# A change to a kernel

A Trainium2 kernel in raw Bass. Each change is traced through the code before it is run; then its result is given, and at the end why.

## The inputs

The reference program's inputs, by name, type and shape:

~~~text
x: float32 [2, 1024, 256]
ctx_1024: float32 [2, 154, 256]
mask_1x1xSxS2_bk1: bool [1, 1, 1024, 154]
L0_xattn_Wq: float32 [256, 1024]
L0_xattn_bq: float32 [1024]
L0_xattn_Wk: float32 [256, 1024]
L0_xattn_bk: float32 [1024]
L0_xattn_Wv: float32 [256, 1024]
L0_xattn_bv: float32 [1024]
L0_xattn_Wo: float32 [1024, 256]
L0_xattn_bo: float32 [256]
L0_ffn_norm_g: float32 [256]
L0_ffn_norm_b: float32 [256]
L0_ffn_slot_g: float32 [256]
L0_ffn_slot_b: float32 [256]
L0_ffn_scale: float32 [1]
L0_ffn_slot_embeds: float32 [16, 64, 256]
L0_ffn_Wg: float32 [16, 256, 512]
L0_ffn_bg: float32 [16, 512]
L0_ffn_Wu: float32 [16, 256, 512]
L0_ffn_bu: float32 [16, 512]
L0_ffn_Wd: float32 [16, 512, 256]
L0_ffn_bd: float32 [16, 256]
~~~

## The kernel

This version passes the check below. Parts that the changes do not touch are left out, as marked.

~~~python
from contextlib import ExitStack
import concourse.bass as bass
from concourse import mybir
P = 128
F32 = mybir.dt.float32
F32R = mybir.dt.float32r
BF16 = mybir.dt.bfloat16
U8 = mybir.dt.uint8
ALU = mybir.AluOpType
ACT = mybir.ActivationFunctionType
AX = mybir.AxisListType.X
EPS = 1e-5
MASKED = -1e30
FAR = 3e38
NS, NT, NA = 3, 2, 3
WK, WV, WQ, WO = range(4)
LOW_DVE = ((WK, 0), (WK, 1), (WQ, 0))
PROLOGUE = [
    ("cT", 0), ("zeros", 0), ("warm", 4), ("zeros", 1), ("split", WK, 0), ("LN", 0), ("cT", 1), ("bk",),
    ("split", WQ, 0), ("K", 0), ("XN", 0), ("warm", 4), ("K", 1), ("xT", 0, 0), ("xT", 0, 1), ("mask",),
    ("split", WK, 1), ("Q", 0, 0), ("K", 2), ("zeros", 3), ("split", WV, 0),
]
EARLY = {
# ... lines 24 to 38 left out
STEP = "R1 S00 S01 PV0 T0 LN R0 PV1 Q0 XN S10 Q1 T2 S11 T1 xT0 Y0 xT1 Y1"
LATER_DVE = {
# ... lines 41 to 44 left out
LATER_ACT = {
# ... lines 46 to 49 left out
LATER_POOL = {
    "R1": 1, "SA": -0.5, "S10": -1, "T1": 5, "Q0": 1, "SB": -2, ("zeros", 0): -3, "PV1": 3, "Q1": 1, "XN": -3,
    "xT1": -0.5, "T0": 2, "Y1": -2,
}
N2_AT = 19
A_LATE = 2
FIRST_LOW_DVE = ((0, 1), (0, 2), (1, 0), (1, 1))
FIRST_AT = {10: [('B', 0)], 11: [('W', 0, 1)], 12: [('B', 1), ('W', 0, 0)], 14: [('W', 0, 2), ('W', 1, 2)]}
SLOTS_TAIL = [
    ("W", 1, 0), ("sT", 15), ("GU", 0), ("W", 1, 1),
]
SLOTS_HEAD = [
    ("H", 0), ("MX", 1, 0), ("H", 1), ("D", 0), ("MX", 1, 1), ("MB", 1, 0),
]
LATER_SLOTS_ACT = {
    "GU": 3.5, ("E", 0): 4, ("E", 1): 4, ("E", 2): 4, "W": -2, "A": -1,
}
LATER_SLOTS_DVE = {
    "GU": 3.5, "L": 1, "A": 4, ("C", 0): 4, "N2": 2,
}
LATER_SLOTS_POOL = {
    "E": 1.5, ("C", 1): -1, ("W", 1, 2): -4,
}
LATER_EXPERTS_ACT = {
    "C": 2, "GU": 1, ("C", 1): 1,
}
LATER_EXPERTS_DVE = {
    "HT": -2, "GU": -1,
}
STORE_LAG = 3
PASSES = ((0, 0), (1, 0), (0, 1))
LEFT_LAST = ((0, 0), (0, 1), (1, 0))
# ... lines 82 to 86 left out
        now, nxt, last, before = n < steps, n + 1 < steps, 1 <= n <= steps, n >= 2
        norm, result = q == 1 and g + 1 < groups, q == 1 and g >= 1
        parts = {"Q0": [("Q", n + 1, 0)] * nxt, "Q1": [("Q", n + 1, 1)] * nxt,
                 "S00": [("S", n, 0, 0)] * now, "S01": [("S", n, 0, 1)] * now,
                 "S10": [("S", n, 1, 0)] * now, "S11": [("S", n, 1, 1)] * now,
                 "R0": [("R", n, 0)] * now, "R1": [("R", n - 1, 1)] * last,
                 "T0": [("T", n - 1, 0)] * last, "T1": [("T", n - 1, 1)] * last, "T2": [("T", n - 1, 2)] * last,
                 "PV0": [("PV", n - 2, 0)] * before, "PV1": [("PV", n - 2, 1)] * before,
# ... lines 95 to 101 left out
def part(ev):
    return {"S": lambda: f"S{ev[2]}{ev[3]}", "T": lambda: f"T{ev[2]}", "Q": lambda: f"Q{ev[2]}",
            "PV": lambda: f"PV{ev[2]}", "R": lambda: f"R{ev[2]}", "Y": lambda: f"Y{ev[2]}",
            "xT": lambda: f"xT{ev[2]}"}.get(ev[0], lambda: ev[0])()
def later(order, by):
    at = [i + by.get(ev, by.get(part(ev), by.get(ev[0], 0))) for i, ev in enumerate(order)]
    return [order[i] for i in sorted(range(len(order)), key=lambda i: (at[i], i))]
def in_order(order, *numbers):
    for no in numbers:
        kept = [no[ev] for ev in order if ev in no]
        assert kept == sorted(kept), "an engine's events leave the order of the counts that it raises"
def program(nc, io):
# ... lines 114 to 120 left out
    B, N, D = x.shape
    SK = ctx.shape[1]
    DM = Wq.shape[1]
    DH = 64
    E, SLOTS, _ = slot_embeds.shape
    F = Wg.shape[2]
    KD = D // P
    TILES = B * N // P
    TB = N // P
    GROUPS = TILES // 2
    PAIRS = DM // P
    QUADS = PAIRS // 2
    TAIL = SK - P
    PK = 2 * SK
    T4 = 4 * TAIL
    ES = E * SLOTS
    ST = ES // P
    FT = F // P
    DN = D + 2
# ... lines 140 to 142 left out
    for ev in attention_schedule(GROUPS, QUADS):
# ... lines 144 to 151 left out
    for k, ev in enumerate(norms):
# ... lines 153 to 157 left out
    first = [ev for ev in prologue + attention if ev[0] in ("K", "V")]
    assert sorted(first) == sorted([("K", p) for p in range(PAIRS)] + [
        ("V", b, c, t) for b in range(B) for c in range(2) for t in range(2)])
    LAST_K, LAST_V = [[ev for ev in first if ev[0] == kind][-1] for kind in ("K", "V")]
    logits = []
    for i in range(TILES):
        logits += [("x2T", i + 1)] * (i + 1 < TILES) + [("N2", i + 3)] * (i + 3 < TILES) + [("L", i)]
        logits += [("A", i)] * (i < TILES - A_LATE)
        logits += {TB: [("MX", 0, 0)], TB + 2: [("MB", 0, 0), ("MX", 0, 1)], TB + 4: [("MB", 0, 1)],
                   TB + 5: [("E", 0)], TB + 6: [("E", 1)], TB + 7: [("E", 2)]}.get(i, [])
    slots = list(SLOTS_HEAD)
    for n in range(B * ST):
        slots += [("H", n + 2)] * (n + 2 < B * ST) + [("E", n + 3)] * (n + 3 < B * ST) + [("D", n + 1)] * (n + 1 < B * ST)
        slots += [("A", TILES - A_LATE + n)] * (n < A_LATE)
        slots += [("MB", 1, 1)] * (n == 0) + [("sT", n)] * (n + 1 < B * ST) + FIRST_AT.get(n, [])
    slots += SLOTS_TAIL
    experts = []
    for e in range(E):
        experts += [("GU", e + 1)] * (e + 1 < E) + [("HT", e)] + [("EO", e - 1)] * (e >= 1)
    experts.remove(("EO", E - 2))
    experts.remove(("HT", E - 1))
    experts += [("C", 0), ("C", 1), ("HT", E - 1), ("EO", E - 2), ("CT", 0, 0), ("CT", 0, 1), ("EO", E - 1)]
    pieces = [ev[1:] for ev in slots if ev[0] == "W"]
    assert sorted(pieces) == [(e, w) for e in range(2) for w in range(3)]
    for kind, e, *_ in [("GU", 0)] + experts:
        if e + 2 < E and kind == "GU":
            pieces += [(e + 2, 0), (e + 2, 1)]
        elif e + 2 < E and kind == "EO":
            pieces += [(e + 2, 2)]
    piece_no = {piece: i for i, piece in enumerate(pieces)}
    combine = []
    for i in range(TILES):
        combine += [("CT", i + 1, 0), ("CT", i + 1, 1)] * (i + 1 < TILES) + [("C", i + 2)] * (i + 2 < TILES)
        combine += [("CO", i)]
    acc_no, t_no, s_no, high_no, v_no, tail_no = {}, {}, {}, {}, {}, {}
    for ev in prologue + attention + logits + slots + experts + combine:
        if ev[0] in ("cT", "K", "V", "xT", "Q", "PV", "Y", "seT", "x2T", "MX", "MB", "D", "sT", "HT", "EO", "CO"):
# ... lines 195 to 201 left out
        if ev[0] in ("cT", "K", "xT", "Q", "PV", "seT", "x2T", "sT", "HT"):
# ... lines 203 to 211 left out
    def sb(stack, name, shape, dt=F32):
        return stack.enter_context(nc.sbuf_tensor(name, shape, dt))
    def halves(stack, name, shape):
        return [sb(stack, name + "_high", shape, F32R), sb(stack, name + "_low", shape, F32R)]
    def weight_halves(stack, name, shape):
        high = sb(stack, name + "_high", shape, F32R)
        at = -(-nc.sbuf_base // 32) * 32
        low = sb(stack, name + "_low", shape, F32R)
        return [high, low, nc.alloc_sbuf_tensor_at(name + "_raw", shape, F32, offset=at)]
    def sem(name):
        return top.enter_context(nc.semaphore(name))
# ... lines 223 to 232 left out
    neg_amax = sb(top, "neg_amax", [P, TILES])
# ... lines 234 to 239 left out
    def small(name, half, at, shape, dt=F32):
        return nc.alloc_sbuf_tensor_at(name, shape, dt, offset=room + 4 * (half * PAIRS * PK + at))
# ... lines 242 to 282 left out
    sT = halves(ffn, "sT", [P, KD, E, B, SLOTS])
    lg = ExitStack()
    lsb = sb(lg, "lsb", [P, TILES, ES])
# ... lines 286 to 290 left out
    colmax = sb(lg, "colmax", [P, B, ES])
# ... lines 292 to 308 left out
    disp_f = [small("disp_f0", 0, 0, [P, TB, P]), small("disp_f1", 0, TB * P, [P, TB, P]),
              colmax[:, 0].rearrange("p (t n) -> p t n", t=TB)]
    disp0 = [small("disp0_high", 1, 0, [P, TB, P], F32R), small("disp0_low", 1, TB * P, [P, TB, P], F32R)]
    disp = [[disp0[s][:]] + [wkq[s][:, k].rearrange("p (t n) -> p t n", t=TB) for k in range(2)] for s in range(2)]
    ex = ExitStack()
    RAW = 6
    w_raw = sb(ex, "w_raw", [P, RAW, 1024])
    BW = 2 * F + D
    b_row = sb(ex, "b_row", [P, BW], F32R)
    gate = sb(ex, "gate", [P, F])
    outb = gate[:].rearrange("p (s d) -> p s d", s=2)
    eo = halves(ex, "eo", [P, B, ST, D])
    w_gu = [nc.alloc_sbuf_tensor_at("w_gu_" + half, [P, 2, 2, KD, F], F32R, offset=at)
            for half, at in zip(("high", "low"), x2_at)]
    b_raw = nc.alloc_sbuf_tensor_at("b_raw", [E, BW], F32, offset=colmax_at + 4 * ES)
    sb(ex, "under_weights", [P, (colmax_at - nc.sbuf_base) // 4])
    hT = halves(ex, "hT", [P, 2, FT, P])
    lraw = sb(ex, "lraw", [P, 3, ES])
    ex.close()
    w_d = [w[:, :, :].rearrange("p r (f d) -> p r f d", f=FT) for w in wkq]
    b_pick = small("b_pick", 0, 2 * TB * P, [P, E], F32R)
    hid = small("hid", 0, 0, [P, 2, F])
    cb = ExitStack()
    combT = halves(cb, "combT", [P, 2, ST, P])
    cb.close()
    ffn.close()
    assert NS + NT + NA == 8 and NA <= 4
    ps = top.enter_context(nc.psum_tensor("ps", [P, 8, 512], F32))
    def acc(no):
        return ps[:, NS + NT + no % NA, :]
    d_ctx, d_bk, d_x, d_x_rest, d_small, d_bo, d_mask, d_gain, d_se = (sem(s) for s in (
        "d_ctx", "d_bk", "d_x", "d_x_rest", "d_small", "d_bo", "d_mask", "d_gain", "d_se"))
    d_w = [[sem(f"d_w{w}_first"), sem(f"d_w{w}_second")] for w in ("k", "v", "q", "o")]
    d_raw = [sem(f"d_raw{i}") for i in range(RAW)]
    d_bias = sem("d_bias")
    d_lst = sem("d_lst")
    d_lld = [sem(f"d_lld{i}") for i in range(3)]
# ... lines 346 to 348 left out
    acc_full, acc_high, acc_free = sem("acc_full"), sem("acc_high"), sem("acc_free")
# ... lines 350 to 361 left out
    l_full, l_ready, amax_ready, colmax_ready = sem("l_full"), sem("l_ready"), sem("amax_ready"), sem("colmax_ready")
    diag_ready = sem("diag_ready")
    d_shift, d_exp, d_high, d_low = (sem(s) for s in ("d_shift", "d_exp", "d_high", "d_low"))
    w_high, gate_low, up_low, down_low, b_high, b_low = (sem(s) for s in (
        "w_high", "gate_low", "up_low", "down_low", "b_high", "b_low"))
    first_low = [[sem(f"first_low{e}{w}") for w in range(3)] for e in range(2)]
    gu_full, gate_ready, hid_ready = sem("gu_full"), sem("gate_ready"), sem("hid_ready")
    c_ready, ct_full, ct_high, ct_low, out_ready = (sem(s) for s in (
        "c_ready", "ct_full", "ct_high", "ct_low", "out_ready"))
    ATT_END = acc_no[("Y", GROUPS - 1, 1)] + 1
    SLOTS_END = acc_no[("sT", B * ST - 1)] + 1
    def wait_used(eng, ev):
        eng.wait_ge(acc_free, acc_no[ev] + 1)
    def wait_high(eng, ev):
        eng.wait_ge(acc_high, high_no[ev] + 1)
    def wait_done(eng, ev):
        eng.wait_ge(acc_full, acc_no[ev] + 1)
    def low_made(e, w):
        return (first_low[e][w], 1) if e < 2 else ((gate_low, up_low, down_low)[w], e - 1)
    def weight_piece(e, w):
        return [(w_gu[s][:, e % 2, w] if w < 2 else w_d[s][:, e % 2]) for s in range(2)]
    def weight_half(i, c):
        parts = [wk, wvo, wkq, wvo][i]
        if parts is wvo:
            parts = [w[:, :].rearrange("p (k n) -> p k n", k=KD) for w in parts]
        return [w[:, :, c * 512:(c + 1) * 512] for w in parts]
    def key_blocks(p, src):
        keys = src[:, 0:B * SK].rearrange("p (b s) -> p b s", b=B)
        return [(slice(0, DH), slice(0, SK), keys[0:DH]), (slice(DH, P), slice(SK, PK), keys[DH:P])]
    def keys_over(eng):
        wait_done(eng, LAST_K)
        eng.wait_ge(mask_ready, 1)
    def values_over(eng):
        wait_done(eng, LAST_V)
        eng.wait_ge(v_low, 2 * B)
    block = top.enter_context(nc.Block())
    @block.sync
    def _(sp):
# ... lines 400 to 402 left out
        def load_half(i, c):
            sp.dma_start(weight_half(i, c)[2], weights[i][:, :, c * 512:(c + 1) * 512]).then_inc(d_w[i][c], 16)
# ... lines 405 to 416 left out
        sp.dma_start(bo_b[:], bo.unsqueeze(0).to_broadcast([P, D])).then_inc(d_bo, 16)
        sp.dma_start(x1[:, 2:TILES], x_t[:, 2:TILES]).then_inc(d_x_rest, 16)
        sp.dma_start(gain[:], norm_g.unsqueeze(0).to_broadcast([P, D])).then_inc(d_gain, 16)
        sp.dma_start(shift[:], norm_b.unsqueeze(0).to_broadcast([P, D])).then_inc(d_gain, 16)
# ... lines 421 to 426 left out
        sp.dma_start(sc_b[:], scale.unsqueeze(0).to_broadcast([P, 1])).then_inc(d_se, 16)
        l_t = logits_dram.rearrange("(t p) s -> p t s", p=P)
        for i in range(TILES):
            sp.wait_ge(l_ready, i + 1)
            sp.dma_start(l_t[:, i], lsb[:, i]).then_inc(d_lst, 16)
        sp.wait_ge(d_shift, ST)
        sp.wait_ge(colmax_ready, TB)
        sp.wait_ge(amax_ready, TB)
        wait_done(sp, ("MX", 1, 1))
        sp.wait_ge(d_lst, 16 * TILES)
        for bias, at in ((bg, 0), (bu, F), (bd, 2 * F)):
            sp.dma_start(b_raw[:, at:at + bias.shape[1]], bias).then_inc(d_bias, 16)
        for i, (e, w) in enumerate(pieces):
            if i >= RAW:
                sp.wait_ge(w_high, i - RAW + 1)
                e0, w0 = pieces[i - RAW]
                sp.wait_ge(*low_made(e0, w0))
            view = (Wg, Wu, Wd)[w][e].rearrange("(k p) n -> p k n", p=P)
            sp.dma_start(w_raw[:, i % RAW].rearrange("p (k n) -> p k n", k=view.shape[1]), view)\
                .then_inc(d_raw[i % RAW], 16)
        out_t = out.rearrange("b (t p) d -> p (b t) d", p=P)
        sp.wait_ge(acc_free, SLOTS_END)
        sp.wait_ge(b_low, 1)
        for i in range(TILES + STORE_LAG):
            if i < TILES:
                if i >= 3:
                    sp.wait_ge(ct_full, 2 * (i - 2))
                sp.dma_start(lraw[:, i % 3], l_t[:, i]).then_inc(d_lld[i % 3], 16)
            if i >= STORE_LAG:
                o = i - STORE_LAG
                sp.wait_ge(out_ready, o + 1)
                sp.dma_start(out_t[:, o], outb[:, o % 2]).then_inc(d_out[o % 2], 16)
        for s in d_out:
            sp.wait_ge(s, 16 * TILES // 2)
    @block.gpsimd
    def _(pool):
        steps = [0]
        def link(ins):
            steps[0] += 1
            ins.then_inc(pool_step, 1)
            pool.wait_ge(pool_step, steps[0])
# ... lines 468 to 471 left out
        def step(ev):
# ... lines 473 to 537 left out
            elif ev[0] == "x2T":
                i = ev[1]
                pool.wait_ge(x2_high, i + 1)
                pool.tensor_tensor(x2[1][:, i, 0:D], x2f[:, i % 3], x2[0][:, i, 0:D], ALU.subtract).then_inc(x2_low, 1)
            elif ev[0] == "E":
                n = ev[1]
                b, t = divmod(n, ST)
                wait_used(pool, ("MB", b, 1))
                if n < 3:
                    wait_done(pool, ("MX", 0, 1))
                    wait_used(pool, ("seT", ST - 1))
                else:
                    pool.wait_ge(d_low, n - 2)
                pool.tensor_tensor(disp_f[n % 3][:], lsb[:, b * TB:(b + 1) * TB, t * P:(t + 1) * P],
                                   nb_b[:, b, t * P:(t + 1) * P].unsqueeze(1).to_broadcast([P, TB, P]), ALU.add)\
                    .then_inc(d_shift, 1)
            elif ev[0] == "W" and ev[1:] not in FIRST_LOW_DVE:
                weight_low(ev[1], ev[2])
        def weight_low(e, w):
            i = piece_no[e, w]
            pool.wait_ge(w_high, i + 1)
            high, low = weight_piece(e, w)
            pool.tensor_tensor(low, w_raw[:, i % RAW].rearrange("p (k n) -> p k n", k=KD if w == 0 else FT), high,
                               ALU.subtract).then_inc(low_made(e, w)[0], 1)
        for ev in order_pool + later(logits + slots, LATER_SLOTS_POOL):
            step(ev)
# ... lines 564 to 567 left out
    def _(act):
        def high_half(ev, dst, src, bias=0.0):
            wait_done(act, ev)
            act.activation(dst, src, ACT.Identity, bias=bias).then_inc(acc_high, 1)
        def split_weights(i, c):
            if i != WO or c == 0:
                act.wait_ge(d_w[i][c], 16)
            if i == WO:
                wait_done(act, LAST_V)
            high, _, raw = weight_half(i, c)
            act.activation(high, raw, ACT.Identity, scale=DH ** -0.5 if i == WK else 1.0).then_inc(split_high[i], 1)
        def weights_high(e, w):
            i = piece_no[e, w]
            act.wait_ge(d_raw[i % RAW], 16 * (i // RAW + 1))
            if e >= 2:
                act.wait_ge(gu_full, e - 1) if w < 2 else wait_done(act, ("EO", e - 2))
            else:
                wait_done(act, ("D", (B * ST - 3 if w == 2 else ST - 1) if e == 0 else B * ST - (2 if w == 2 else 1)))
            act.copy(weight_piece(e, w)[0],
                     w_raw[:, i % RAW].rearrange("p (k n) -> p k n", k=KD if w < 2 else FT)).then_inc(w_high, 1)
        def step(ev):
            no = acc_no.get(ev)
# ... lines 590 to 607 left out
            elif ev[0] == "VH":
                _, b, c = ev
                wait_used(act, ("V", b, c, 1))
                act.copy(vt[0][:, b, 2 * c:2 * c + 2, :], v_f[:]).then_inc(vt_high, 1)
            elif ev[0] == "xT":
                high_half(ev, xT[0][:, ev[2]], acc(no)[:, 0:2 * P])
# ... lines 614 to 649 left out
            elif ev[0] == "x2T":
                i = ev[1]
                high_half(ev, x2T[0][:, i % 2], acc(no)[:, 0:2 * P].rearrange("p (k s) -> p k s", k=KD))
                if i == 0:
                    act.wait_ge(acc_free, ATT_END)
                act.copy(x2[0][:, i, 0:D], x2f[:, i % 3]).then_inc(x2_high, 1)
            elif ev[0] == "L":
                i = ev[1]
                act.wait_ge(l_full, i + 1)
                act.copy(lsb[:, i].rearrange("p (c n) -> p c n", c=2), ps[:, 2 * (i % 2):2 * (i % 2) + 2, :])\
                    .then_inc(l_ready, 1)
            elif ev[0] == "E":
                n = ev[1]
                act.wait_ge(d_shift, n + 1)
                act.activation(disp_f[n % 3][:], disp_f[n % 3][:], ACT.Exp).then_inc(d_exp, 1)
            elif ev[0] == "H":
                n = ev[1]
                if n >= 3:
                    wait_done(act, ("D", n - 3))
                elif n == 0:
                    act.wait_ge(x2_low, TILES)
                else:
                    act.wait_ge(l_full, TILES)
                act.wait_ge(d_exp, n + 1)
                act.copy(disp[0][n % 3], disp_f[n % 3][:]).then_inc(d_high, 1)
            elif ev[0] == "sT":
                b, t = divmod(ev[1], ST)
                wait_done(act, ev)
# ... lines 678 to 683 left out
            elif ev == ("B", 1):
                act.wait_ge(d_bias, 48)
                act.wait_ge(const_dve, 3)
                act.copy(b_row[0:E], b_raw[:]).then_inc(b_high, 1)
            elif ev[0] == "GU":
                e = ev[1]
                act.wait_ge(gu_full, e + 1)
                if e >= 1:
                    act.wait_ge(hid_ready, e)
                act.activation(gate[:], ps[:, 2 * (e % 2), :], ACT.Gelu).then_inc(gate_ready, 1)
                if e + 2 < E:
                    weights_high(e + 2, 0)
                    weights_high(e + 2, 1)
            elif ev[0] == "HT":
                e = ev[1]
                high_half(ev, hT[0][:, e % 2].rearrange("p f s -> p (f s)"), acc(no))
            elif ev[0] == "EO" and ev[1] + 2 < E:
                weights_high(ev[1] + 2, 2)
            elif ev[0] == "C":
                i = ev[1]
                act.wait_ge(d_lld[i % 3], 16 * (i // 3 + 1))
                act.activation(lraw[:, i % 3], lraw[:, i % 3], ACT.Exp, bias=neg_amax[:, i:i + 1],
                               accum_out=csum[:, i:i + 1]).then_inc(c_ready, 1)
            elif ev[0] == "CT":
                _, i, c = ev
                k = 2 * i + c
                act.wait_ge(ct_full, k + 1)
                if k == 0:
                    for w in range(3):
                        act.wait_ge(*low_made(E - 1, w))
                    act.wait_ge(w_high, 3 * E)
                if i >= 2:
                    wait_done(act, ("CO", i - 2))
                act.copy(combT[0][:, i % 2, 4 * c:4 * c + 4].rearrange("p t n -> p (t n)"), ps[:, k % 4, :])\
                    .then_inc(ct_high, 1)
        for ev in order_act + later(logits + slots, LATER_SLOTS_ACT):
            step(ev)
        for ev in later(experts, LATER_EXPERTS_ACT) + combine:
            step(ev)
    @block.vector
    def _(dve):
        steps = [0]
        def link(ins):
            steps[0] += 1
            ins.then_inc(dve_step, 1)
            dve.wait_ge(dve_step, steps[0])
        def low_half(ev, dst, src, high, bias=None):
            dve.wait_ge(acc_high, high_no[ev] + 1)
            if bias is None:
                dve.tensor_tensor(dst, src, high, ALU.subtract).then_inc(acc_free, 1)
            else:
                dve.scalar_tensor_tensor(out=dst, in0=src, scalar=bias, in1=high, op0=ALU.add, op1=ALU.subtract)\
                    .then_inc(acc_free, 1)
        dve.memset(eps[:], EPS)
        dve.memset(mhalf[:], -0.5)
        dve.memset(ones[:], 1.0).then_inc(const_dve, 1)
        def weight_low(e, w):
            i = piece_no[e, w]
            high, low = weight_piece(e, w)
            dve.wait_ge(w_high, i + 1)
            dve.tensor_tensor(low, w_raw[:, i % RAW].rearrange("p (k n) -> p k n", k=KD if w < 2 else FT), high,
                              ALU.subtract).then_inc(low_made(e, w)[0], 1)
# ... lines 746 to 748 left out
        def step(ev):
# ... lines 750 to 906 left out
            elif ev[0] == "N2":
# ... lines 908 to 913 left out
                dve.tensor_scalar(x2f[:, i % 3], x1[:, i], mv2[:, i, 0:1], rstd2[:, i:i + 1],
                                  ALU.subtract, ALU.mult).then_inc(x2_centered, 1)
            elif ev[0] == "x2T":
                i = ev[1]
                if i == 1:
                    dve.wait_ge(acc_free, ATT_END)
                    dve.memset(x2[0][:, :, D:D + 1].bitcast(F32), 1.0)
                    dve.memset(x2[0][:, :, D + 1:DN].bitcast(F32), 0.0)
                    dve.memset(x2[1][:, :, D:DN].bitcast(F32), 0.0).then_inc(const_dve, 1)
                low_half(ev, x2T[1][:, i % 2], acc(no)[:, 0:2 * P].rearrange("p (k s) -> p k s", k=KD), x2T[0][:, i % 2])
            elif ev[0] == "L":
                i = ev[1]
                dve.wait_ge(l_ready, i + 1)
                b = i // TB
                if i % TB:
                    dve.wait_ge(colmax_ready, i)
                first = lsb[:, i] if i % TB == 0 else colmax[:, b]
                dve.tensor_tensor(colmax[:, b], first, lsb[:, i], ALU.max).then_inc(colmax_ready, 1)
            elif ev[0] == "A":
                i = ev[1]
                dve.tensor_reduce(neg_amax[:, i:i + 1], lsb[:, i], AX, ALU.max, negate=True).then_inc(amax_ready, 1)
            elif ev[0] == "MX":
                _, b, c = ev
                wait_done(dve, ev)
                if (b, c) != (0, 0):
                    wait_done(dve, ("MB", (2 * b + c - 1) // 2, (c + 1) % 2))
                part_nb = nb[:, 4 * c:4 * c + 4]
                dve.tensor_reduce(part_nb, acc(no).rearrange("p (t n) -> p t n", t=4), AX, ALU.max, negate=True)\
                    .then_inc(acc_free, 1)
                wait_used(dve, ev)
                dve.tensor_tensor(diag[:], ident[:].unsqueeze(1).to_broadcast([P, 4, P]),
                                  part_nb.unsqueeze(2).to_broadcast([P, 4, P]), ALU.mult).then_inc(diag_ready, 1)
            elif ev[0] == "MB":
                _, b, c = ev
                wait_done(dve, ev)
                dve.tensor_copy(nb_b[:, b, c * 512:(c + 1) * 512], acc(no)).then_inc(acc_free, 1)
            elif ev[0] == "H":
                n = ev[1]
                dve.wait_ge(d_high, n + 1)
                if n == 0:
                    dve.wait_ge(l_full, TILES)
                dve.tensor_tensor(disp[1][n % 3], disp_f[n % 3][:], disp[0][n % 3], ALU.subtract).then_inc(d_low, 1)
            elif ev[0] == "D":
                n = ev[1]
                wait_done(dve, ev)
                if n >= 2:
                    wait_done(dve, ("sT", n - 2))
                link(dve.reciprocal(den[:, n % 2:n % 2 + 1], acc(no)[:, D:D + 1]))
                dve.tensor_scalar(slot_f[:, n % 2], acc(no)[:, 0:D], den[:, n % 2:n % 2 + 1], None, ALU.mult)\
                    .then_inc(acc_free, 1)
            elif ev[0] == "sT":
                b, t = divmod(ev[1], ST)
                dve.wait_ge(acc_high, high_no[ev] + 1)
                for k in range(KD):
                    at = (slice(None), k, slice(2 * t, 2 * t + 2), b)
                    ins = dve.tensor_tensor(sT[1][at], acc(no)[:, k * P:(k + 1) * P].rearrange("p (e s) -> p e s", e=2),
                                            sT[0][at], ALU.subtract)
                ins.then_inc(acc_free, 1)
            elif ev[0] == "W" and ev[1:] in FIRST_LOW_DVE:
                weight_low(ev[1], ev[2])
            elif ev == ("B", 0):
                dve.wait_ge(d_shift, ST)
                dve.wait_ge(d_lst, 16 * TILES)
                dve.memset(b_row[:].bitcast(F32), 0.0)
                dve.tensor_tensor(b_pick[:], ident[:, 0:E], ident[:, 32:32 + E], ALU.add).then_inc(const_dve, 1)
            elif ev == ("B", 1):
                dve.wait_ge(const_dve, 3)
                dve.wait_ge(b_high, 1)
                dve.tensor_tensor(b_row[32:32 + E], b_raw[:], b_row[0:E], ALU.subtract).then_inc(b_low, 1)
            elif ev[0] == "GU":
                e = ev[1]
                dve.wait_ge(gate_ready, e + 1)
                if e >= 2:
                    wait_done(dve, ("HT", e - 2))
                dve.tensor_tensor(hid[:, e % 2], ps[:, 2 * (e % 2) + 1, :], gate[:], ALU.mult)\
                    .then_inc(hid_ready, 1)
                if e + 2 < E:
                    weight_low(e + 2, 1)
# ... lines 992 to 995 left out
            elif ev[0] == "EO":
# ... lines 997 to 1002 left out
                for b, at in enumerate(places):
                    ins = dve.tensor_tensor(eo[1][at], acc(no)[64 * b:64 * b + 64, 0:D], eo[0][at], ALU.subtract)
                ins.then_inc(acc_free, 1)
            elif ev[0] == "C":
                i = ev[1]
# ... lines 1008 to 1010 left out
            elif ev[0] == "CT":
# ... lines 1012 to 1015 left out
                dve.tensor_tensor(combT[1][at].rearrange("p t n -> p (t n)"), ps[:, k % 4, :],
                                  combT[0][at].rearrange("p t n -> p (t n)"), ALU.subtract).then_inc(ct_low, 1)
            elif ev[0] == "CO":
                i = ev[1]
# ... lines 1020 to 1026 left out
                dve.wait_ge(out_ready, i + 1)
                dve.engine_nop().then_inc(acc_free, 1)
        for ev in order_dve + later(logits + slots, LATER_SLOTS_DVE):
            step(ev)
        for ev in later(experts, LATER_EXPERTS_DVE) + combine:
            step(ev)
    @block.tensor
    def _(pe):
        def bank(ev):
            no = acc_no[ev]
            if no >= NA:
                pe.wait_ge(acc_free, no - NA + 1)
            return acc(no)
        pe.wait_ge(const_pool, 1)
        def step(ev):
            if ev[0] == "warm":
                for _ in range(ev[1]):
                    pe.matmul(ps[:, 0, :], ident16[:], ident16[:].unsqueeze(1).to_broadcast([P, 4, P]),
# ... lines 1045 to 1185 left out
            elif ev[0] == "L":
                i = ev[1]
                wait_used(pe, ("x2T", i))
                if i >= 2:
                    pe.wait_ge(l_ready, i - 1)
                elif i == 0:
                    pe.wait_ge(s_min, len(s_no))
                    pe.wait_ge(t_free, len(t_no))
# ... lines 1194 to 1201 left out
            elif ev[0] == "MX":
                _, b, c = ev
                dst = bank(ev)
                pe.wait_ge(colmax_ready, TB * (b + 1))
                for t in range(4):
                    ins = pe.transpose(dst[:, t * P:(t + 1) * P], colmax[:, b, (4 * c + t) * P:(4 * c + t + 1) * P],
# ... lines 1208 to 1215 left out
            elif ev[0] == "D":
                n = ev[1]
                b = n // ST
                dst = bank(ev)
                pe.wait_ge(d_low, n + 1)
                if n == 0:
                    pe.wait_ge(x2_low, TILES)
                    pe.wait_ge(const_dve, 2)
                for r, (s, m) in enumerate(PASSES):
# ... lines 1225 to 1235 left out
            elif ev[0] == "GU":
                e = ev[1]
                if e >= 2:
                    pe.wait_ge(hid_ready, e - 1)
                if e % 2 == 0:
                    wait_used(pe, ("sT", ST + e // 2))
                if e == 0:
                    pe.wait_ge(l_ready, TILES)
                banks = [ps[:, 2 * (e % 2) + w, :] for w in range(2)]
                for w, dst in enumerate(banks):
                    pe.wait_ge(w_high, piece_no[e, w] + 1)
                    for r, (s, m) in enumerate(PASSES):
                        if m == 1:
                            pe.wait_ge(*low_made(e, w))
                        for k in range(KD):
                            pe.matmul(dst, sT[s][:, k, e].rearrange("p b s -> p (b s)"), w_gu[m][:, e % 2, w, k],
                                      start=(r == 0 and k == 0), stop=False)
                if e == 0:
                    pe.wait_ge(b_low, 1)
                for w, dst in enumerate(banks):
                    ins = pe.matmul(dst, b_pick[:, e:e + 1].to_broadcast([P, P]), b_row[:, w * F:(w + 1) * F], start=False, stop=True)
                ins.then_inc(gu_full, 1)
            elif ev[0] == "HT":
                e = ev[1]
                dst = bank(ev)
                pe.wait_ge(hid_ready, e + 1)
                for f in range(FT):
                    ins = pe.transpose(dst[:, f * P:(f + 1) * P], hid[:, e % 2, f * P:(f + 1) * P], ident[:])
                ins.then_inc(acc_full, 1)
            elif ev[0] == "EO":
                e = ev[1]
                dst = bank(ev)
                wait_used(pe, ("HT", e))
                pe.wait_ge(*low_made(e, 2))
                pe.matmul(dst[:, 0:D], b_pick[:, e:e + 1].to_broadcast([P, P]), b_row[:, 2 * F:BW], start=True, stop=False)
                for r, (s, m) in enumerate(PASSES):
                    for f in range(FT):
                        ins = pe.matmul(dst[:, 0:D], hT[s][:, e % 2, f], w_d[m][:, e % 2, f],
                                        start=False, stop=(r == 2 and f == FT - 1))
                ins.then_inc(acc_full, 1)
            elif ev[0] == "CT":
# ... lines 1277 to 1279 left out
                if k >= 4:
                    pe.wait_ge(ct_low, k - 3)
                else:
                    pe.wait_ge(hid_ready, E)
                for t in range(4):
                    ins = pe.transpose(ps[:, k % 4, t * P:(t + 1) * P], lraw[:, i % 3, (4 * c + t) * P:(4 * c + t + 1) * P],
                                       ident[:])
                ins.then_inc(ct_full, 1)
            elif ev[0] == "CO":
                i = ev[1]
                b = i // TB
                dst = bank(ev)
                pe.wait_ge(ct_low, 2 * i + 2)
                wait_used(pe, ("EO", E - 1))
                for r, (s, m) in enumerate(PASSES):
                    for t in range(ST):
                        ins = pe.matmul(dst[:, 0:D], combT[s][:, i % 2, t], eo[m][:, b, t],
                                        start=(r == 0 and t == 0), stop=(r == 2 and t == ST - 1))
                ins.then_inc(acc_full, 1)
        for ev in prologue + attention + logits + slots + experts + combine:
            step(ev)
    top.close()
_INS = ['x', 'ctx_1024', 'mask_1x1xSxS2_bk1', 'L0_xattn_Wq', 'L0_xattn_bq', 'L0_xattn_Wk', 'L0_xattn_bk',
# ... lines 1303 to 1305 left out
def kernel(**inputs):
# ... lines 1307 to 1312 left out
    for name in _INS:
        a = _np.ascontiguousarray(inputs[name])
        arrays[f"in_{name}_dram"] = a
        io[name] = nc.dram_tensor(f"in_{name}_dram", a.shape, _mybir.dt.from_np(a.dtype), kind="ExternalInput").ap()
    shape = inputs["x"].shape
    slots = inputs["L0_ffn_slot_embeds"].shape
    io["out"] = nc.dram_tensor("out_0_dram", shape, _mybir.dt.float32, kind="ExternalOutput").ap()
    io["logits"] = nc.dram_tensor("logits_dram", (shape[0] * shape[1], slots[0] * slots[1]),
# ... lines 1321 to 1325 left out
~~~

## The check

Each version is built for the chip and then run in the instruction-level simulator with its race detector on. The run must end, and the outputs must be finite and agree with the reference within bounds. A version can fail by a data race, a semaphore race, a deadlock, NaN or inf, wrong values, a read of memory that it has not written, or a refusal by the build. The simulator fills memory that was never written with NaN and refuses most reads of bytes that still belong to an earlier tile.

## Change 1, to the kernel above

~~~diff
--- before.py
+++ after.py
@@ -53,28 +53,32 @@
 }
 N2_AT = 19
 A_LATE = 2
-FIRST_LOW_DVE = ((0, 1), (0, 2), (1, 0), (1, 1))
-FIRST_AT = {10: [('B', 0)], 11: [('W', 0, 1)], 12: [('B', 1), ('W', 0, 0)], 14: [('W', 0, 2), ('W', 1, 2)]}
+FIRST_LOW_DVE = ((0, 2), (1, 0))
+FIRST_AT = {9: [('C', 0)], 10: [('C', 1)], 11: [('C', 2)], 12: [('W', 0, 0)], 13: [('B', 0), ('W', 0, 1)], 14: [('W', 0, 2), ('B', 1), ('W', 1, 2)]}
 SLOTS_TAIL = [
-    ("W", 1, 0), ("sT", 15), ("GU", 0), ("W", 1, 1),
+    ("sT", 15), ("GU", 0), ("W", 1, 0), ("W", 1, 1),
+]
+EXPERTS_TAIL = [
+    ("HT", 14), ("EO", 13), ("CT", 0, 0), ("HT", 15), ("CT", 0, 1), ("EO", 14), ("EO", 15), ("COa", 0),
 ]
 SLOTS_HEAD = [
     ("H", 0), ("MX", 1, 0), ("H", 1), ("D", 0), ("MX", 1, 1), ("MB", 1, 0),
 ]
+LOGITS_AT = {8: [('MX', 0, 0)], 10: [('MB', 0, 0), ('MX', 0, 1)], 12: [('MB', 0, 1)], 13: [('E', 0)], 14: [('E', 1)], 15: [('E', 2)]}
 LATER_SLOTS_ACT = {
-    "GU": 3.5, ("E", 0): 4, ("E", 1): 4, ("E", 2): 4, "W": -2, "A": -1,
+    "GU": 3.5, ("E", 0): 4, ("E", 1): 4, ("E", 2): 7, "sT": 2,
 }
 LATER_SLOTS_DVE = {
-    "GU": 3.5, "L": 1, "A": 4, ("C", 0): 4, "N2": 2,
+    "GU": 3.5, "L": 1, "A": 4, "E": 1, ("C", 2): 0.5,
 }
 LATER_SLOTS_POOL = {
-    "E": 1.5, ("C", 1): -1, ("W", 1, 2): -4,
+    "E": 1.5, ("C", 0): 1, ("L", 14): -4, ("L", 13): 0.5, "L": 0.5, ("C", 1): 2, ("E", 8): 3.5,
 }
 LATER_EXPERTS_ACT = {
-    "C": 2, "GU": 1, ("C", 1): 1,
+    "C": 2, ("EO", 14): -0.5,
 }
 LATER_EXPERTS_DVE = {
-    "HT": -2, "GU": -1,
+    "HT": -2, "GU": -1, "C": -0.5,
 }
 STORE_LAG = 3
 PASSES = ((0, 0), (1, 0), (0, 1))
@@ -163,8 +167,7 @@
     for i in range(TILES):
         logits += [("x2T", i + 1)] * (i + 1 < TILES) + [("N2", i + 3)] * (i + 3 < TILES) + [("L", i)]
         logits += [("A", i)] * (i < TILES - A_LATE)
-        logits += {TB: [("MX", 0, 0)], TB + 2: [("MB", 0, 0), ("MX", 0, 1)], TB + 4: [("MB", 0, 1)],
-                   TB + 5: [("E", 0)], TB + 6: [("E", 1)], TB + 7: [("E", 2)]}.get(i, [])
+        logits += LOGITS_AT.get(i, [])
     slots = list(SLOTS_HEAD)
     for n in range(B * ST):
         slots += [("H", n + 2)] * (n + 2 < B * ST) + [("E", n + 3)] * (n + 3 < B * ST) + [("D", n + 1)] * (n + 1 < B * ST)
@@ -172,22 +175,23 @@
         slots += [("MB", 1, 1)] * (n == 0) + [("sT", n)] * (n + 1 < B * ST) + FIRST_AT.get(n, [])
     slots += SLOTS_TAIL
     experts = []
-    for e in range(E):
-        experts += [("GU", e + 1)] * (e + 1 < E) + [("HT", e)] + [("EO", e - 1)] * (e >= 1)
-    experts.remove(("EO", E - 2))
-    experts.remove(("HT", E - 1))
-    experts += [("C", 0), ("C", 1), ("HT", E - 1), ("EO", E - 2), ("CT", 0, 0), ("CT", 0, 1), ("EO", E - 1)]
+    for e in range(E - 2):
+        experts += [("GU", e + 1), ("HT", e)] + [("EO", e - 1)] * (e >= 1)
+    experts += [("GU", E - 1)] + EXPERTS_TAIL
     pieces = [ev[1:] for ev in slots if ev[0] == "W"]
     assert sorted(pieces) == [(e, w) for e in range(2) for w in range(3)]
     for kind, e, *_ in [("GU", 0)] + experts:
         if e + 2 < E and kind == "GU":
             pieces += [(e + 2, 0), (e + 2, 1)]
-        elif e + 2 < E and kind == "EO":
+        elif kind == "GU" and e + 2 == E:
+            pieces += [(E - 1, 2)]
+        elif e + 3 < E and kind == "EO":
             pieces += [(e + 2, 2)]
     piece_no = {piece: i for i, piece in enumerate(pieces)}
+    low_no = {(e, w): sum(1 for e0, w0 in pieces[:i + 1] if w0 == w and e0 >= 2) for i, (e, w) in enumerate(pieces)}
     combine = []
     for i in range(TILES):
-        combine += [("CT", i + 1, 0), ("CT", i + 1, 1)] * (i + 1 < TILES) + [("C", i + 2)] * (i + 2 < TILES)
+        combine += [("CT", i + 1, 0), ("CT", i + 1, 1)] * (i + 1 < TILES) + [("C", i + 2)] * (1 <= i < TILES - 2)
         combine += [("CO", i)]
     acc_no, t_no, s_no, high_no, v_no, tail_no = {}, {}, {}, {}, {}, {}
     for ev in prologue + attention + logits + slots + experts + combine:
@@ -312,30 +316,33 @@
     disp = [[disp0[s][:]] + [wkq[s][:, k].rearrange("p (t n) -> p t n", t=TB) for k in range(2)] for s in range(2)]
     ex = ExitStack()
     RAW = 6
+    lraw = sb(ex, "lraw", [P, 3, ES])
+    raw_at = -(-nc.sbuf_base // 32) * 32
     w_raw = sb(ex, "w_raw", [P, RAW, 1024])
     BW = 2 * F + D
     b_row = sb(ex, "b_row", [P, BW], F32R)
     gate = sb(ex, "gate", [P, F])
     outb = gate[:].rearrange("p (s d) -> p s d", s=2)
-    eo = halves(ex, "eo", [P, B, ST, D])
+    eo = [sb(ex, "eo_high", [P, B, ST, D], F32R)]
     w_gu = [nc.alloc_sbuf_tensor_at("w_gu_" + half, [P, 2, 2, KD, F], F32R, offset=at)
             for half, at in zip(("high", "low"), x2_at)]
     b_raw = nc.alloc_sbuf_tensor_at("b_raw", [E, BW], F32, offset=colmax_at + 4 * ES)
     sb(ex, "under_weights", [P, (colmax_at - nc.sbuf_base) // 4])
-    hT = halves(ex, "hT", [P, 2, FT, P])
-    lraw = sb(ex, "lraw", [P, 3, ES])
+    eo.append(sb(ex, "eo_low", [P, B, ST, D], F32R))
     ex.close()
     w_d = [w[:, :, :].rearrange("p r (f d) -> p r f d", f=FT) for w in wkq]
     b_pick = small("b_pick", 0, 2 * TB * P, [P, E], F32R)
     hid = small("hid", 0, 0, [P, 2, F])
-    cb = ExitStack()
-    combT = halves(cb, "combT", [P, 2, ST, P])
-    cb.close()
+    hT = [small("hT_high", 1, 0, [P, 2, FT, P], F32R), small("hT_low", 1, 2 * F, [P, 2, FT, P], F32R)]
+    comb = nc.alloc_sbuf_tensor_at("comb", [P, 2, 2, ST, P], F32R, offset=raw_at)
+    combT = [comb[:, :, h] for h in range(2)]
     ffn.close()
     assert NS + NT + NA == 8 and NA <= 4
     ps = top.enter_context(nc.psum_tensor("ps", [P, 8, 512], F32))
     def acc(no):
         return ps[:, NS + NT + no % NA, :]
+    def exp_of(n):
+        return ps[:, 2 * (n % 2):2 * (n % 2) + 2, :].rearrange("p c (t n) -> p (c t) n", n=P)
     d_ctx, d_bk, d_x, d_x_rest, d_small, d_bo, d_mask, d_gain, d_se = (sem(s) for s in (
         "d_ctx", "d_bk", "d_x", "d_x_rest", "d_small", "d_bo", "d_mask", "d_gain", "d_se"))
     d_w = [[sem(f"d_w{w}_first"), sem(f"d_w{w}_second")] for w in ("k", "v", "q", "o")]
@@ -377,8 +384,13 @@
     def wait_done(eng, ev):
         eng.wait_ge(acc_full, acc_no[ev] + 1)
     def low_made(e, w):
-        return (first_low[e][w], 1) if e < 2 else ((gate_low, up_low, down_low)[w], e - 1)
+        if e < 2:
+            return first_low[e][w], 1
+        return (gate_low, up_low, down_low)[w], low_no[e, w]
     def weight_piece(e, w):
+        if (e, w) == (E - 1, 2):
+            return [w_gu[s][:, E % 2, 0].rearrange("p k n -> p (k n)").rearrange("p (f d) -> p f d", f=FT)
+                    for s in range(2)]
         return [(w_gu[s][:, e % 2, w] if w < 2 else w_d[s][:, e % 2]) for s in range(2)]
     def weight_half(i, c):
         parts = [wk, wvo, wkq, wvo][i]
@@ -427,7 +439,7 @@
         sp.dma_start(sc_b[:], scale.unsqueeze(0).to_broadcast([P, 1])).then_inc(d_se, 16)
         l_t = logits_dram.rearrange("(t p) s -> p t s", p=P)
         for i in range(TILES):
-            sp.wait_ge(l_ready, i + 1)
+            sp.wait_ge(l_ready, 2 * (i + 1))
             sp.dma_start(l_t[:, i], lsb[:, i]).then_inc(d_lst, 16)
         sp.wait_ge(d_shift, ST)
         sp.wait_ge(colmax_ready, TB)
@@ -437,6 +449,9 @@
         for bias, at in ((bg, 0), (bu, F), (bd, 2 * F)):
             sp.dma_start(b_raw[:, at:at + bias.shape[1]], bias).then_inc(d_bias, 16)
         for i, (e, w) in enumerate(pieces):
+            if i == RAW - 1:
+                sp.wait_ge(d_shift, B * ST)
+                sp.wait_ge(amax_ready, TB + 1)
             if i >= RAW:
                 sp.wait_ge(w_high, i - RAW + 1)
                 e0, w0 = pieces[i - RAW]
@@ -445,12 +460,9 @@
             sp.dma_start(w_raw[:, i % RAW].rearrange("p (k n) -> p k n", k=view.shape[1]), view)\
                 .then_inc(d_raw[i % RAW], 16)
         out_t = out.rearrange("b (t p) d -> p (b t) d", p=P)
-        sp.wait_ge(acc_free, SLOTS_END)
-        sp.wait_ge(b_low, 1)
         for i in range(TILES + STORE_LAG):
-            if i < TILES:
-                if i >= 3:
-                    sp.wait_ge(ct_full, 2 * (i - 2))
+            if 3 <= i < TILES:
+                sp.wait_ge(ct_full, 2 * (i - 2))
                 sp.dma_start(lraw[:, i % 3], l_t[:, i]).then_inc(d_lld[i % 3], 16)
             if i >= STORE_LAG:
                 o = i - STORE_LAG
@@ -547,7 +559,7 @@
                     wait_done(pool, ("MX", 0, 1))
                     wait_used(pool, ("seT", ST - 1))
                 else:
-                    pool.wait_ge(d_low, n - 2)
+                    pool.wait_ge(d_exp, n - 2)
                 pool.tensor_tensor(disp_f[n % 3][:], lsb[:, b * TB:(b + 1) * TB, t * P:(t + 1) * P],
                                    nb_b[:, b, t * P:(t + 1) * P].unsqueeze(1).to_broadcast([P, TB, P]), ALU.add)\
                     .then_inc(d_shift, 1)
@@ -580,7 +592,7 @@
             i = piece_no[e, w]
             act.wait_ge(d_raw[i % RAW], 16 * (i // RAW + 1))
             if e >= 2:
-                act.wait_ge(gu_full, e - 1) if w < 2 else wait_done(act, ("EO", e - 2))
+                act.wait_ge(gu_full, e - (w < 2)) if w < 2 or e == E - 1 else wait_done(act, ("EO", e - 2))
             else:
                 wait_done(act, ("D", (B * ST - 3 if w == 2 else ST - 1) if e == 0 else B * ST - (2 if w == 2 else 1)))
             act.copy(weight_piece(e, w)[0],
@@ -656,12 +668,16 @@
             elif ev[0] == "L":
                 i = ev[1]
                 act.wait_ge(l_full, i + 1)
-                act.copy(lsb[:, i].rearrange("p (c n) -> p c n", c=2), ps[:, 2 * (i % 2):2 * (i % 2) + 2, :])\
-                    .then_inc(l_ready, 1)
+                for c in range(2):
+                    act.copy(lsb[:, i, c * 512:(c + 1) * 512], ps[:, 2 * (i % 2) + c, :]).then_inc(l_ready, 1)
             elif ev[0] == "E":
                 n = ev[1]
                 act.wait_ge(d_shift, n + 1)
-                act.activation(disp_f[n % 3][:], disp_f[n % 3][:], ACT.Exp).then_inc(d_exp, 1)
+                if n >= 2:
+                    act.wait_ge(d_low, n - 1)
+                else:
+                    act.wait_ge(colmax_ready, TILES - 1 + n)
+                act.activation(exp_of(n), disp_f[n % 3][:], ACT.Exp).then_inc(d_exp, 1)
             elif ev[0] == "H":
                 n = ev[1]
                 if n >= 3:
@@ -671,7 +687,7 @@
                 else:
                     act.wait_ge(l_full, TILES)
                 act.wait_ge(d_exp, n + 1)
-                act.copy(disp[0][n % 3], disp_f[n % 3][:]).then_inc(d_high, 1)
+                act.copy(disp[0][n % 3], exp_of(n)).then_inc(d_high, 1)
             elif ev[0] == "sT":
                 b, t = divmod(ev[1], ST)
                 wait_done(act, ev)
@@ -694,24 +710,31 @@
                 if e + 2 < E:
                     weights_high(e + 2, 0)
                     weights_high(e + 2, 1)
+                elif e + 2 == E:
+                    weights_high(E - 1, 2)
             elif ev[0] == "HT":
                 e = ev[1]
                 high_half(ev, hT[0][:, e % 2].rearrange("p f s -> p (f s)"), acc(no))
-            elif ev[0] == "EO" and ev[1] + 2 < E:
+            elif ev[0] == "EO" and ev[1] + 3 < E:
                 weights_high(ev[1] + 2, 2)
             elif ev[0] == "C":
                 i = ev[1]
-                act.wait_ge(d_lld[i % 3], 16 * (i // 3 + 1))
-                act.activation(lraw[:, i % 3], lraw[:, i % 3], ACT.Exp, bias=neg_amax[:, i:i + 1],
+                if i < 3:
+                    act.wait_ge(amax_ready, i + 1)
+                    act.wait_ge(d_shift, ST)
+                    act.wait_ge(d_lst, 16 * TILES)
+                else:
+                    act.wait_ge(d_lld[i % 3], 16 * (i // 3))
+                act.activation(lraw[:, i % 3], lsb[:, i] if i < 3 else lraw[:, i % 3], ACT.Exp, bias=neg_amax[:, i:i + 1],
                                accum_out=csum[:, i:i + 1]).then_inc(c_ready, 1)
             elif ev[0] == "CT":
                 _, i, c = ev
                 k = 2 * i + c
                 act.wait_ge(ct_full, k + 1)
-                if k == 0:
-                    for w in range(3):
-                        act.wait_ge(*low_made(E - 1, w))
-                    act.wait_ge(w_high, 3 * E)
+                if i < 2 and c == 0:
+                    for e, w in pieces[3 * E - RAW + 2 * i:3 * E - RAW + 2 * i + 2]:
+                        act.wait_ge(w_high, piece_no[e, w] + 1)
+                        act.wait_ge(*low_made(e, w))
                 if i >= 2:
                     wait_done(act, ("CO", i - 2))
                 act.copy(combT[0][:, i % 2, 4 * c:4 * c + 4].rearrange("p t n -> p (t n)"), ps[:, k % 4, :])\
@@ -923,12 +946,17 @@
                 low_half(ev, x2T[1][:, i % 2], acc(no)[:, 0:2 * P].rearrange("p (k s) -> p k s", k=KD), x2T[0][:, i % 2])
             elif ev[0] == "L":
                 i = ev[1]
-                dve.wait_ge(l_ready, i + 1)
                 b = i // TB
                 if i % TB:
                     dve.wait_ge(colmax_ready, i)
-                first = lsb[:, i] if i % TB == 0 else colmax[:, b]
-                dve.tensor_tensor(colmax[:, b], first, lsb[:, i], ALU.max).then_inc(colmax_ready, 1)
+                for c in range(2):
+                    dve.wait_ge(l_ready, 2 * i + c + 1)
+                    most, src = colmax[:, b, c * 512:(c + 1) * 512], ps[:, 2 * (i % 2) + c, :]
+                    if i % TB == 0:
+                        ins = dve.tensor_copy(most, src)
+                    else:
+                        ins = dve.tensor_tensor(most, src, most, ALU.max)
+                ins.then_inc(colmax_ready, 1)
             elif ev[0] == "A":
                 i = ev[1]
                 dve.tensor_reduce(neg_amax[:, i:i + 1], lsb[:, i], AX, ALU.max, negate=True).then_inc(amax_ready, 1)
@@ -952,7 +980,7 @@
                 dve.wait_ge(d_high, n + 1)
                 if n == 0:
                     dve.wait_ge(l_full, TILES)
-                dve.tensor_tensor(disp[1][n % 3], disp_f[n % 3][:], disp[0][n % 3], ALU.subtract).then_inc(d_low, 1)
+                dve.tensor_tensor(disp[1][n % 3], exp_of(n), disp[0][n % 3], ALU.subtract).then_inc(d_low, 1)
             elif ev[0] == "D":
                 n = ev[1]
                 wait_done(dve, ev)
@@ -972,7 +1000,7 @@
             elif ev[0] == "W" and ev[1:] in FIRST_LOW_DVE:
                 weight_low(ev[1], ev[2])
             elif ev == ("B", 0):
-                dve.wait_ge(d_shift, ST)
+                dve.wait_ge(d_shift, B * ST)
                 dve.wait_ge(d_lst, 16 * TILES)
                 dve.memset(b_row[:].bitcast(F32), 0.0)
                 dve.tensor_tensor(b_pick[:], ident[:, 0:E], ident[:, 32:32 + E], ALU.add).then_inc(const_dve, 1)
@@ -1038,6 +1066,14 @@
                 pe.wait_ge(acc_free, no - NA + 1)
             return acc(no)
         pe.wait_ge(const_pool, 1)
+        def combine_over(dst, i, parts, first, last):
+            pe.wait_ge(ct_low, 2 * i + 2)
+            wait_used(pe, ("EO", E - 1 if last else E - 3))
+            for r, (s, m) in enumerate(PASSES):
+                for t in parts:
+                    ins = pe.matmul(dst[:, 0:D], combT[s][:, i % 2, t], eo[m][:, i // TB, t],
+                                    start=(first and r == 0 and t == parts[0]), stop=(last and r == 2 and t == ST - 1))
+            return ins
         def step(ev):
             if ev[0] == "warm":
                 for _ in range(ev[1]):
@@ -1187,7 +1223,7 @@
                 i = ev[1]
                 wait_used(pe, ("x2T", i))
                 if i >= 2:
-                    pe.wait_ge(l_ready, i - 1)
+                    pe.wait_ge(colmax_ready, i - 1)
                 elif i == 0:
                     pe.wait_ge(s_min, len(s_no))
                     pe.wait_ge(t_free, len(t_no))
@@ -1240,7 +1276,7 @@
                 if e % 2 == 0:
                     wait_used(pe, ("sT", ST + e // 2))
                 if e == 0:
-                    pe.wait_ge(l_ready, TILES)
+                    pe.wait_ge(d_low, B * ST)
                 banks = [ps[:, 2 * (e % 2) + w, :] for w in range(2)]
                 for w, dst in enumerate(banks):
                     pe.wait_ge(w_high, piece_no[e, w] + 1)
@@ -1270,7 +1306,7 @@
                 pe.matmul(dst[:, 0:D], b_pick[:, e:e + 1].to_broadcast([P, P]), b_row[:, 2 * F:BW], start=True, stop=False)
                 for r, (s, m) in enumerate(PASSES):
                     for f in range(FT):
-                        ins = pe.matmul(dst[:, 0:D], hT[s][:, e % 2, f], w_d[m][:, e % 2, f],
+                        ins = pe.matmul(dst[:, 0:D], hT[s][:, e % 2, f], weight_piece(e, 2)[m][:, f],
                                         start=False, stop=(r == 2 and f == FT - 1))
                 ins.then_inc(acc_full, 1)
             elif ev[0] == "CT":
@@ -1280,21 +1316,21 @@
                 if k >= 4:
                     pe.wait_ge(ct_low, k - 3)
                 else:
-                    pe.wait_ge(hid_ready, E)
+                    pe.wait_ge(hid_ready, E - 1 + k // 2)
                 for t in range(4):
                     ins = pe.transpose(ps[:, k % 4, t * P:(t + 1) * P], lraw[:, i % 3, (4 * c + t) * P:(4 * c + t + 1) * P],
                                        ident[:])
                 ins.then_inc(ct_full, 1)
+            elif ev[0] == "COa":
+                i = ev[1]
+                combine_over(bank(("CO", i)), i, range(ST - 1), True, False)
             elif ev[0] == "CO":
                 i = ev[1]
-                b = i // TB
-                dst = bank(ev)
-                pe.wait_ge(ct_low, 2 * i + 2)
-                wait_used(pe, ("EO", E - 1))
-                for r, (s, m) in enumerate(PASSES):
-                    for t in range(ST):
-                        ins = pe.matmul(dst[:, 0:D], combT[s][:, i % 2, t], eo[m][:, b, t],
-                                        start=(r == 0 and t == 0), stop=(r == 2 and t == ST - 1))
+                if ("COa", i) in experts:
+                    wait_used(pe, ("EO", E - 1))
+                    ins = combine_over(acc(acc_no[ev]), i, range(ST - 1, ST), False, True)
+                else:
+                    ins = combine_over(bank(ev), i, range(ST), True, True)
                 ins.then_inc(acc_full, 1)
         for ev in prologue + attention + logits + slots + experts + combine:
             step(ev)
~~~

### Trace

1. The hunks in order.
   - Constants: `FIRST_LOW_DVE` shrinks to `((0, 2), (1, 0))`; `FIRST_AT`, `SLOTS_TAIL`, `EXPERTS_TAIL` and the `LATER_*` tables reorder events; C 0 to 2 move into the slots phase.
   - Event lists: experts, `pieces`, `low_no` and combine are rebuilt.
   - SBUF: `lraw` goes first in `ex`, `eo_low` over `colmax`, `hT` into `small` half 1, `comb` at `raw_at`.
   - PSUM: `exp_of(n)` puts the dispatch exponent in banks 0-3.
   - `weight_piece(15, 2)` moves into `w_gu`.
   - SP: `l_ready` counts double, waits at `i == RAW - 1`, `lraw` loads only from tile 3.
   - Pool: E waits `d_exp`.
   - ACT: weight waits, split L, E into PSUM, C from `lsb`, CT waits.
   - DVE: L reads PSUM, H reads `exp_of`, B 0 waits `d_shift` 16.
   - PE: `combine_over`, `COa`, EO's operand `weight_piece(e, 2)[m][:, f]`, and the L, GU and CT waits.

2. Sizes. `LOGITS_AT` and the tail give TB = 8, TILES = 16, E = 16, and `sT` 15 gives B*ST = 16. A `w_raw` slot is 1024 words and holds KD*F or FT*D, with gate and outb sharing F = 2*D: D = 256, KD = 2, F = 512, FT = 4, ES = 1024.

3. Logits and PSUM. DVE L waits `l_ready` 2i+c+1, so it reads bank c only after ACT has copied it; ACT is then in the other bank. Does PE overwrite early? L i waits `colmax_ready` i-1, raised after both banks of tile i-2 are read. That keeps the banks apart, as the Trainium skill's PSUM page asks of two engines on one bank.

4. E order on ACT. Can E 0 precede a copy it depends on? Number E 0 as 0: x2T 15 is 1, L 14 is 2, E 1 is 3, L 15 is 4, E 2 is 5, H 0 is 6, H 1 is 8, H 2 is 12. With the shifts E 0 sits at 4, after L 14; it needs `colmax_ready` 15, which needs L 14 only. E 1 sits at 7, after L 15, and needs 16. E 2 sits at 12, ahead of H 2, and needs `d_low` 1 from H 0. No cycle there. E 3 needs `d_low` 2, so bank pair 2-3 has been read by DVE H 1. GU 0 waits `d_low` 16.

5. Lists. `pieces`: 6 first, 28 from GU 0-13, one (15,2) from GU 14, 13 from EO 0-12, total 48. The ends are 43 (15,0), 44 (15,1), 45 (13,2), 46 (15,2), 47 (14,2). `low_no` for (15,2) is 14 and for (14,2) is 15, in piece order. ACT takes them in the same order: W 1,0 and W 1,1 come before GU 0, whose shift is 3.5. C 0-2 are in slots and C 3-15 in combine, each once. The Pool loop over later pieces is left out.

6. SBUF. If `ex` starts at the base of `lsb`, as its overlays imply, `lraw` slots 0-2 are `lsb` tiles 0-2 and C works in place after `amax_ready` i+1, `d_shift` 8 and `d_lst` 256. `w_raw` slots 0-4 are tiles 3-7 and slot 5 is tile 8, guarded by `d_shift` 16 and `amax_ready` 9. `b_row` lies in tiles 9-10, and B 0 waits `d_shift` 16. `comb` for i = 0 lies on slots 0-1, whose last pieces are 42 and 43; for i = 1 on slots 2-3, pieces 44 and 45. CT waits for exactly these. `eo_low` takes 16 KiB at `colmax_at`, where `hT` and `lraw` took 20 KiB. `hT` takes 2048 words over `disp0`, last read by D 15, ahead of HT 0 on PE. These placements hold.

7. Tail. (15,2) is written after `gu_full` 15, so GU 14 is done with `w_gu[..., 0, 0]`. CT k = 0, 1 needs GU 14's banks freed: `hid_ready` 15; k = 2, 3 needs 16. `COa` 0 sums t = 0..6, filled by experts 0-13, and waits for EO 13; CO 0 adds t = 7 after EO 15 into the same accumulator. Sound.

8. The first weights. `elif ev[0] == "W" and ev[1:] not in FIRST_LOW_DVE: weight_low(ev[1], ev[2])` on Pool. Which pieces does Pool now take? Before: (0,0) and (1,2). Now: (0,0), (0,1), (1,1), (1,2). Pool's own `weight_low`, untouched by the diff, reads `w_raw[:, i % RAW].rearrange("p (k n) -> p k n", k=KD if w == 0 else FT)`. DVE's copy and `weights_high` both say `w < 2`.

9. Run by hand.
   - (0,0): in0 is [128, 2, 512], high and low [128, 2, 512]. Equal.
   - (1,2): in0 is [128, 4, 256], `w_d` [128, 4, 256]. Equal.
   - (0,1): w = 1, so k = FT = 4 and in0 is [128, 4, 256]; `weight_piece(0, 1)` gives `w_gu[s][:, 0, 1]`, which is [128, 2, 512]. in0 and in1/out disagree.
   - (1,1): the same disagreement, with `w_gu[s][:, 1, 1]`.

   In the version before, Pool's first pieces never had w = 1, and up lows of later experts are made on DVE (`weight_low(e + 2, 1)`), so the test `w == 0` was enough. It no longer is.

10. Could the mismatch be harmless? Both patterns cover 1024 contiguous words per partition, so streamed flat they would pair correctly. An elementwise `tensor_tensor` is stated with operands of one shape, however, and every printed call rearranges or broadcasts its operands to match. [4, 256] against [2, 512] is not a broadcast either. Whether the builder compares shapes or counts is not printed, and the Trainium skill does not say; this is the remaining doubt.

11. Weighing. The orders, counts and overlays traced above are guarded. The one disagreement is Pool's subtraction for pieces (0,1) and (1,1), met while the program is being built, before any schedule matters. The forecast is a refusal of that operand shape by the build; should only element counts be compared, the version would likely pass.

Verdict before the run: the build refuses it (chance of passing: 30 in 100).

### Result

The version passed the check. It also gave the right result on a Trainium2 chip.

## Why change 1 passed

A near version failed with a data race:

~~~text
RaceCondition: Single-core race (core 0)
READ(wkq_low) without proper synchronization with prior op WRITE(wkq_low) which is Pool instruction #332, but this READ is only synchronized with Pool instructions through #331.
Prior Instruction I-1004 :  PL TensorTensor wait:S[w_high]>=48 out=[dt.float32r@wkq_low_set:[[2048, 128], [1, 1024]]] in=[dt.float32@w_raw_set+5120:[[6144, 128], [1, 1024]], dt.float32r@wkq_high_set:[[2048, 128], [1, 1024]]] op=AluOpType.subtract  update:S[down_low]++1
[cut]
~~~

From that version to this one (the hunks that bear on the fault; 3 others are left out):

~~~diff
--- before.py
+++ after.py
@@ -178,7 +189,8 @@
             pieces += [(e + 2, 2)]
     piece_no = {piece: i for i, piece in enumerate(pieces)}
+    low_no = {(e, w): sum(1 for e0, w0 in pieces[:i + 1] if w0 == w and e0 >= 2) for i, (e, w) in enumerate(pieces)}
     combine = []
     for i in range(TILES):
-        combine += [("C", i + 3)] * (i + 3 < TILES) + [("CT", i + 1, 0), ("CT", i + 1, 1)] * (i + 1 < TILES)
+        combine += [("CT", i + 1, 0), ("CT", i + 1, 1)] * (i + 1 < TILES) + [("C", i + 2)] * (1 <= i < TILES - 2)
         combine += [("CO", i)]
     acc_no, t_no, s_no, high_no, v_no, tail_no = {}, {}, {}, {}, {}, {}
@@ -373,5 +385,7 @@
         eng.wait_ge(acc_full, acc_no[ev] + 1)
     def low_made(e, w):
-        return (first_low[e][w], 1) if e < 2 else ((gate_low, up_low, down_low)[w], e - 1)
+        if e < 2:
+            return first_low[e][w], 1
+        return (gate_low, up_low, down_low)[w], low_no[e, w]
     def weight_piece(e, w):
         if (e, w) == (E - 1, 2):
~~~

The riskiest place is the shared count `down_low`. `pieces` puts (15,2) at index 46, ahead of (14,2) at 47, so numbering by expert no longer matches the order of the increments. `low_no[e, w]` counts in piece order: (2,2) to (13,2) give 1 to 12, (15,2) gives 13, (14,2) gives 14. EO 14 waits `pe.wait_ge(*low_made(e, 2))` for 14, EO 15 for 13.

The near version returned `e - 1`: 13 for expert 14. The thirteenth increment belongs to (15,2), so EO 14 could read too early. The message fits: I-1004 is Pool #332, waits `w_high` for 48, reads `w_raw_set+5120` (slot 5, and 47 % 6 = 5) and writes `wkq_low` from offset 0 (expert parity 0), which is piece (14,2). The read was ordered only through #331. The message does not name the reader; it is likely EO 14.

The rule comes from code and message: a counting wait covers a write only if its number is at least that write's place among the increments.

The Pool operands for (0,1) and (1,1), viewed [4, 256] against [2, 512], were accepted; each is 1024 contiguous words per partition in the same order, so the result is right.

The trace in hindsight. Step 10 decided the forecast. "an elementwise `tensor_tensor` is stated with operands of one shape" was taken as a rule, although neither the code nor a skill page states it. Steps 8 and 9 recounted the views correctly, and step 10 itself saw that they pair flat. The printed `w_raw` slot and `w_gu[s][:, e % 2, w]` are each a contiguous run of 1024. The SBUF page of the Trainium skill describes an operand as a start address with step and count pairs, so the split names no different bytes. The pass shows that the build accepts it.

Step 5 says "14" for (15,2) and "15" for (14,2). Experts 2 to 13 give twelve increments, so the values are 13 and 14. The step saw the swapped order but never compared the old `e - 1` with it. Step 7 did not follow EO 15's read, `weight_piece(e, 2)[m][:, f]`, to the moved bytes in `w_gu`. The other counts in steps 3, 4, 6 and 7 hold.

To carry over. When a change reorders the producers that share a counting semaphore, recount each wait from the order in which they increment it. When two views differ only in how they split the same contiguous run, compare the bytes and their order before forecasting a refusal.
